# PSUM merged into one tensor of two parity halves shared by the row and column products, with the schedule of four of the five engines rebuilt around pairs of steps

A Trainium2 kernel in raw Bass, reviewed for correctness before it was run.

## The reference

~~~python
import numpy as np
import jax
import jax.numpy as jnp
def _softmax(x, axis=-1):
    return jax.nn.softmax(x, axis=axis)
def _gelu(x):
    return jax.nn.gelu(x, approximate=True)
def _silu(x):
    return jax.nn.silu(x)
def _sigmoid(x):
    return jax.nn.sigmoid(x)
def _layernorm(x, axis=-1, eps=1e-5):
    m = jnp.mean(x, axis=axis, keepdims=True)
    v = jnp.var(x, axis=axis, keepdims=True)
    return (x - m) / jnp.sqrt(v + eps)
def _scatter_add(tgt, idx, src, axis=0):
    return tgt.at[idx].add(src)
def _segment_sum(src, seg, n):
    return jax.ops.segment_sum(src, seg, n)
kernel_name = 'mk_conv_preact_d1_conv_nchw384_946706'
def setup_inputs(seed: int = 0):
    np.random.seed(seed)
    _w = jnp.asarray
    def _rec_inputs():
        import jax
        import jax.numpy as jnp
        _gk = jax.random.key(seed)
        x = -4.65e-05 + 0.9999 * jax.random.normal(jax.random.fold_in(_gk, 1), (32, 384, 64, 64), jnp.float32)
        return x
    x = _rec_inputs()
    def _L0_conv_setup():
        import jax, jax.numpy as jnp
        from jax import lax
        import numpy as np
        H, W = (64, 64)
        K = 5
        SIGMA = 0.5
        CHAN_PER_POS = 8
        INIT_STRIDE = 16
        BATCH = 32
        def _num_offsets(h, w, s):
            ny = (h - s) // s * 2 + 1
            nx = (w - s) // s * 2 + 1
            return (ny, nx, ny * nx - 1)
        def _displace(x, off_int):
            _, _, _, h, w = x.shape
            def shift_one(xp, dxy):
                dx, dy = (dxy[0], dxy[1])
                ys = jnp.arange(h) - dy
                xs = jnp.arange(w) - dx
                ym = (ys >= 0) & (ys < h)
                xm = (xs >= 0) & (xs < w)
                ysc = jnp.clip(ys, 0, h - 1)
                xsc = jnp.clip(xs, 0, w - 1)
                out = xp[:, :, ysc][:, :, :, xsc]
                return out * (ym[:, None] & xm[None, :]).astype(xp.dtype)
            return jax.vmap(shift_one, in_axes=(1, 0), out_axes=1)(x, off_int)
        key = jax.random.key(seed)
        k1, k2 = jax.random.split(key)
        ny, nx, npos = _num_offsets(H, W, INIT_STRIDE)
        C = npos * CHAN_PER_POS
        x = jax.random.normal(k1, (BATCH, C, H, W), dtype=jnp.float32)
        offs = []
        for ih in range(-(ny // 2), ny // 2 + 1):
            for iw in range(-(nx // 2), nx // 2 + 1):
                if ih == 0 and iw == 0:
                    continue
                offs.append([iw * INIT_STRIDE, ih * INIT_STRIDE])
        offset = jnp.asarray(np.array(offs, dtype=np.float32))
        offset = offset + jax.random.uniform(k2, offset.shape, dtype=jnp.float32, minval=-0.4, maxval=0.4)
        return {'x': x, 'offset': offset}
    _L0_conv_all = _L0_conv_setup()
    _L0_conv_in = {k: v for k, v in _L0_conv_all.items() if k in ('offset', )}
    del _L0_conv_all
    return {
        "x": x,
        "L0_conv_offset": _L0_conv_in["offset"],
    }
def reference(x, L0_conv_offset):
    import jax
    import jax.numpy as jnp
    def _L0_conv_ref(x, offset):
        import jax, jax.numpy as jnp
        from jax import lax
        import numpy as np
        H, W = (64, 64)
        K = 5
        SIGMA = 0.5
        CHAN_PER_POS = 8
        INIT_STRIDE = 16
        BATCH = 32
        def _num_offsets(h, w, s):
            ny = (h - s) // s * 2 + 1
            nx = (w - s) // s * 2 + 1
            return (ny, nx, ny * nx - 1)
        def _displace(x, off_int):
            _, _, _, h, w = x.shape
            def shift_one(xp, dxy):
                dx, dy = (dxy[0], dxy[1])
                ys = jnp.arange(h) - dy
                xs = jnp.arange(w) - dx
                ym = (ys >= 0) & (ys < h)
                xm = (xs >= 0) & (xs < w)
                ysc = jnp.clip(ys, 0, h - 1)
                xsc = jnp.clip(xs, 0, w - 1)
                out = xp[:, :, ysc][:, :, :, xsc]
                return out * (ym[:, None] & xm[None, :]).astype(xp.dtype)
            return jax.vmap(shift_one, in_axes=(1, 0), out_axes=1)(x, off_int)
        B, C, h, w = x.shape
        P = offset.shape[0]
        cpp = C // P
        off_round = jnp.round(offset)
        off_int = off_round.astype(jnp.int32)
        disp = _displace(x.reshape(B, P, cpp, h, w), off_int).reshape(B, C, h, w)
        sub = offset - lax.stop_gradient(off_round)
        c = K // 2
        jj, ii = jnp.meshgrid(jnp.arange(K, dtype=jnp.float32) - c, jnp.arange(K, dtype=jnp.float32) - c, indexing='xy')
        field = jnp.stack([jj, ii], axis=-1)
        d = field[None] + sub[:, None, None, :]
        kernel = jnp.exp(-jnp.sum(d * d, axis=-1) / (2.0 * SIGMA ** 2))
        kernel = kernel / jnp.sum(kernel, axis=(1, 2), keepdims=True)
        kw = jnp.repeat(kernel, cpp, axis=0)[:, None]
        out = lax.conv_general_dilated(disp, kw, window_strides=(1, 1), padding=[(c, c), (c, c)], feature_group_count=C, dimension_numbers=('NCHW', 'OIHW', 'NCHW'))
        return out
    def _gn(v, G=32, eps=1e-5):
        B_, C_, H_, W_ = v.shape
        g = v.reshape(B_, G, C_ // G, H_, W_)
        m = jnp.mean(g, axis=(2, 3, 4), keepdims=True)
        s = jnp.var(g, axis=(2, 3, 4), keepdims=True)
        return ((g - m) / jnp.sqrt(s + eps)).reshape(v.shape)
    def _ln_c(v, eps=1e-6):
        m = jnp.mean(v, axis=1, keepdims=True)
        s = jnp.var(v, axis=1, keepdims=True)
        return (v - m) / jnp.sqrt(s + eps)
    def _ln_t(v, eps=1e-5):
        m = jnp.mean(v, axis=-1, keepdims=True)
        s = jnp.var(v, axis=-1, keepdims=True)
        return (v - m) / jnp.sqrt(s + eps)
    def _to_tokens(v):
        B_, C_, H_, W_ = v.shape
        return v.reshape(B_, C_, H_ * W_).transpose(0, 2, 1)
    def _from_tokens(t, like):
        B_, C_, H_, W_ = like.shape
        return t.transpose(0, 2, 1).reshape(B_, C_, H_, W_)
    x = x + _L0_conv_ref(_gn(x), L0_conv_offset)
    return x
_drawn_inputs = setup_inputs
def setup_inputs(seed=0):
    import zlib
    import numpy as np
    out = dict(_drawn_inputs(seed))
    spreads = {}
    factors = {}
    for name, (base, spread) in spreads.items():
        noise = np.random.default_rng([zlib.crc32(name.encode()), seed]).standard_normal(out[name].shape)
        drawn = base * np.exp(spread * noise) if base else spread * noise
        out[name] = jnp.asarray(drawn.astype(out[name].dtype))
    for name, factor in factors.items():
        out[name] = (out[name] * factor).astype(out[name].dtype)
    return out
~~~

## The kernel before

This version passed the check below.

~~~python
import concourse.bass as bass
from concourse import mybir
from contextlib import ExitStack
F32 = mybir.dt.float32
I32 = mybir.dt.int32
ALU = mybir.AluOpType
ACT = mybir.ActivationFunctionType
AX = mybir.AxisListType
BATCH, CH, HW = 32, 384, 64
P = 128
POSITIONS = 48
B = 2
LANES = 4
R = 4
BLOCKS = HW // R
SUPER = 24
NSUPER = CH // SUPER
Q = SUPER // LANES
POS = 3
QP = Q // POS
GROUPS = 2
QG = Q // GROUPS
ROW = R * HW
STEP = Q * ROW
HALF = QG * ROW
CHUNK = 2 * ROW
CHUNKS = QG
STEPS = BATCH // B
TOTAL = NSUPER * STEPS
SLOTS = 16
PAIR = 2
LEAD = 2
AHEAD = PAIR * (LEAD + 1)
RING = 4
BEHIND = 2
KINDS = R + 1
TAPS = 5
EPS = 1e-5
ROUND = 12582912.0
FAR = 200.0
OUT = 1024.0
def displaced_conv(nc: bass.Bass, x: bass.AP, offset: bass.AP, out: bass.AP):
    def tiled(a):
        return a.rearrange("(m b) (s q a) (h r) w -> m b s (a h) q (r w)", b=B, s=NSUPER, q=Q, a=LANES, r=R)
    x_t, out_t = tiled(x), tiled(out)
    off_row = offset.rearrange("(o p) k -> o (p k)", o=1)
    with ExitStack() as ctx:
        def sb(name, shape, dt=F32):
            return ctx.enter_context(nc.sbuf_tensor(name, shape, dt))
        def sem(name):
            return ctx.enter_context(nc.semaphore(name))
        xin = sb("xin", [P, SLOTS, Q, ROW])
        norm = sb("norm", [P, 2, R, Q * HW])
        y = sb("y", [P, 2, POS, R, LANES, 32])
        stats = sb("stats", [P, RING, PAIR, CHUNKS, 3 * GROUPS])
        summands = sb("summands", [P, PAIR, CHUNKS, 3 * GROUPS])
        both = sb("both", [P, 2, PAIR * GROUPS, 3])
        mean_sq = sb("mean_sq", [P, 2, PAIR * GROUPS])
        minus_mean = sb("minus_mean", [P, 2, PAIR * GROUPS])
        inner = sb("inner", [P, 2, PAIR * GROUPS])
        spread = sb("spread", [P, 2, PAIR * GROUPS])
        var = sb("var", [P, 2, PAIR * GROUPS])
        rstd = sb("rstd", [P, 2, PAIR * GROUPS])
        bias = sb("bias", [P, 2, PAIR * GROUPS])
        mhalf = sb("mhalf", [P, PAIR * GROUPS])
        ones = sb("ones", [P, P])
        next_ay = sb("next_ay", [P, POS, R, P])
        ay = sb("ay", [P, POS, R, P])
        ax = sb("ax", [P, POS, HW])
        lane_i = sb("lane_i", [P, 1], I32)
        lane = sb("lane", [P, 1])
        half_lane = sb("half_lane", [P, 1])
        low_a = sb("low_a", [P, 1])
        low = sb("low", [P, 1])
        image = sb("image", [P, 1])
        same = sb("same", [P, B])
        back = sb("back", [P, 1])
        column_i = sb("column_i", [P, P // B, B], I32)
        column = sb("column", [P, P // B, B])
        grid_i = sb("grid_i", [P, KINDS, HW], I32)
        grid = sb("grid", [P, KINDS, HW])
        src_i = sb("src_i", [P, KINDS], I32)
        src = sb("src", [P, KINDS])
        off = sb("off", [P, POSITIONS, 2])
        offc = sb("offc", [P, POSITIONS, 2])
        rnd_a = sb("rnd_a", [P, POSITIONS, 2])
        rnd = sb("rnd", [P, POSITIONS, 2])
        sub = sb("sub", [P, POSITIONS, 2])
        tap = sb("tap", [P, TAPS, POSITIONS * 2])
        tap_sq = sb("tap_sq", [P, TAPS, POSITIONS * 2])
        tap_e = sb("tap_e", [P, TAPS, POSITIONS * 2])
        tap_sum = sb("tap_sum", [P, POSITIONS, 2])
        tap_inv = sb("tap_inv", [P, POSITIONS, 2])
        shift5 = sb("shift5", [P, POSITIONS, KINDS])
        sub5 = sb("sub5", [P, POSITIONS, KINDS])
        gain = sb("gain", [P, POSITIONS])
        place5 = sb("place5", [P, POSITIONS, KINDS])
        ok_lo = sb("ok_lo", [P, POSITIONS, KINDS])
        ok_hi = sb("ok_hi", [P, POSITIONS, KINDS])
        valid5 = sb("valid5", [P, POSITIONS, KINDS])
        far5 = sb("far5", [P, POSITIONS, KINDS])
        place = sb("place", [P, POSITIONS, KINDS])
        t_int = sb("t_int", [P, POS, KINDS, HW])
        t_full = sb("t_full", [P, POS, KINDS, HW])
        t_isq = sb("t_isq", [P, POS, KINDS, HW])
        t_fsq = sb("t_fsq", [P, POS, KINDS, HW])
        t_exp = sb("t_exp", [P, POS, KINDS, HW])
        t_msk = sb("t_msk", [P, POS, KINDS, HW])
        next_ax = sb("next_ax", [P, POS, HW])
        yp = ctx.enter_context(nc.psum_tensor("yp", [P, LANES, 512], F32))
        xp = ctx.enter_context(nc.psum_tensor("xp", [P, 4, 2, ROW], F32))
        loaded = [sem(f"loaded{i}") for i in range(SLOTS)]
        stored = [sem(f"stored{i}") for i in range(SLOTS)]
        off_loaded = sem("off_loaded")
        bn_done = sem("bn_done")
        summands_free = sem("summands_free")
        copied = sem("copied")
        first_summands = sem("first_summands")
        summands_ready = sem("summands_ready")
        stat_summed = sem("stat_summed")
        first_sums = sem("first_sums")
        sums_ready = sem("sums_ready")
        small = sem("small")
        coef_ready = sem("coef_ready")
        norm0_ready = sem("norm0_ready")
        norm1_ready = sem("norm1_ready")
        norm1_free = sem("norm1_free")
        y_done = sem("y_done")
        y_ready = sem("y_ready")
        x_started = sem("x_started")
        x_done = sem("x_done")
        result0_ready = sem("result0_ready")
        result1_ready = sem("result1_ready")
        consts = sem("consts")
        filled = sem("filled")
        shifts = sem("shifts")
        prep = sem("prep")
        taps_sq = sem("taps_sq")
        taps_exp = sem("taps_exp")
        dist_ready = sem("dist_ready")
        sq_ready = sem("sq_ready")
        exp_ready = sem("exp_ready")
        made = sem("made")
        next_ax_ready = sem("next_ax_ready")
        next_ay_ready = sem("next_ay_ready")
        mats_ready = [sem(f"mats{k}_ready") for k in range(POS)]
        ax_ready = sem("ax_ready")
        block = ctx.enter_context(nc.Block())
        SMALLS = 6
        ADDS = 2
        PAIRS = TOTAL // PAIR
        SPARE = 2
        IOTAS = 2 * LANES + 1 + LANES + 2 * 2
        FILLS = 2
        def run(step):
            def superblock(c, head=False, tail=False):
                for s in range(STEPS):
                    step(c, s, head, tail)
            superblock(0, head=True)
            with nc_engine[0].Fori(1, NSUPER - 1) as c:
                superblock(c)
            superblock(NSUPER - 1, tail=True)
        nc_engine = [None]
        @block.sync
        def _(sync):
            sync.dma_start(off[:, :, :], off_row.to_broadcast([P, 2 * POSITIONS])).then_inc(off_loaded, 16)
            def load(c, s):
                for b in range(B):
                    sync.dma_start(xin[b:P:B, s], x_t[s, b, c]).then_inc(loaded[s], 16)
            for s in range(SLOTS):
                load(0, s)
            with sync.Fori(1, NSUPER) as c:
                for s in range(SLOTS):
                    sync.wait_ge(stored[s], 16 * B * c)
                    load(c, s)
            for s in range(SLOTS):
                sync.wait_ge(stored[s], 16 * B * NSUPER)
        @block.gpsimd
        def _(pool):
            nc_engine[0] = pool
            for a in range(LANES):
                rows = slice(32 * a, 32 * a + 32)
                pool.iota(grid_i[rows, 0:R, :], pattern=[[1, R], [-1, R], [-R, BLOCKS]], base=0,
                          channel_multiplier=R // B).then_inc(consts, 1)
                pool.iota(src_i[rows, 0:R], pattern=[[1, R]], base=0, channel_multiplier=R // B).then_inc(consts, 1)
                pool.iota(lane_i[rows], pattern=[[0, 1]], base=0, channel_multiplier=1).then_inc(consts, 1)
            pool.wait_ge(consts, 3 * LANES)
            pool.iota(column_i[:], pattern=[[0, P // B], [1, B]], base=0, channel_multiplier=0).then_inc(consts, 1)
            pool.wait_ge(consts, 3 * LANES + 1)
            for q in range(QP):
                rows = slice(64 * q, 64 * q + 64)
                pool.iota(grid_i[rows, R:KINDS, :], pattern=[[0, 1], [-1, HW]], base=0,
                          channel_multiplier=1).then_inc(consts, 1)
                pool.iota(src_i[rows, R:KINDS], pattern=[[0, 1]], base=0, channel_multiplier=1).then_inc(consts, 1)
            pool.wait_ge(consts, IOTAS)
            pool.memset(mhalf[:, :], -0.5).then_inc(filled, 1)
            def whole_distances(c):
                if c is 0:
                    pool.wait_ge(shifts, 1)
                else:
                    pool.wait_ge(made, c)
                pool.tensor_tensor(t_int[:], grid[:, None, :, :].to_broadcast([P, POS, KINDS, HW]),
                                   place[:, bass.ds(POS * c, POS), :].unsqueeze(3).to_broadcast([P, POS, KINDS, HW]),
                                   ALU.add).then_inc(dist_ready, 1)
            def full_distances(c):
                pool.wait_ge(dist_ready, 2 * c + 1)
                pool.tensor_tensor(t_full[:], t_int[:],
                                   sub5[:, bass.ds(POS * c, POS), :].unsqueeze(3).to_broadcast([P, POS, KINDS, HW]),
                                   ALU.add).then_inc(dist_ready, 1)
            def column_matrices(c):
                pool.wait_ge(made, c + 1)
                if c is not 0:
                    pool.wait_ge(ax_ready, STEPS * c)
                pool.tensor_tensor(next_ax[:], t_msk[:, :, R, :],
                                   gain[:, bass.ds(POS * c, POS)].unsqueeze(2).to_broadcast([P, POS, HW]),
                                   ALU.mult).then_inc(next_ax_ready, 1)
            def make_summands(pair, j, early=False):
                pool.wait_ge(bn_done, PAIR * CHUNKS * (pair + 1))
                if pair is not 0:
                    pool.wait_ge(stat_summed, pair)
                pool.sem_inc(summands_free, 1)
                source = stats[:, j].rearrange("p t n (g f) -> p (t n g) f", f=3)
                target = summands[:].rearrange("p t n (g f) -> p (t n g) f", f=3)
                pool.tensor_scalar(target[:, :, 1:3], source[:, :, 1:3], 1.0, 0.0, ALU.mult, ALU.add).then_inc(copied, 1)
                pool.wait_ge(copied, pair + 1)
                ready = pool.tensor_tensor(target[:, :, 0:1], source[:, :, 1:2], source[:, :, 1:2], ALU.mult)
                if early:
                    ready.then_inc(first_summands, 1)
                else:
                    ready.then_inc(summands_ready, PAIR)
            def coefficients(pair, v, early=False, used=True):
                mean = both[:, v, :, 1]
                if early:
                    pool.wait_ge(first_sums, pair + 1)
                else:
                    pool.wait_ge(sums_ready, PAIR * (pair - 1))
                if used:
                    pool.wait_ge(norm0_ready, PAIR * (pair - 1))
                    pool.wait_ge(norm1_ready, PAIR * (pair - 1))
                pool.tensor_tensor(mean_sq[:, v], mean, mean, ALU.mult).then_inc(small, 1)
                pool.tensor_scalar(minus_mean[:, v], mean, -1.0, 0.0, ALU.mult, ALU.add).then_inc(small, 1)
                pool.tensor_scalar(inner[:, v], both[:, v, :, 2], 2.0 / CHUNK, EPS, ALU.mult,
                                   ALU.add).then_inc(small, 1)
                pool.wait_ge(small, SMALLS * pair + 3)
                pool.tensor_tensor(spread[:, v], inner[:, v], both[:, v, :, 0], ALU.add).then_inc(small, 1)
                pool.wait_ge(small, SMALLS * pair + 4)
                pool.tensor_tensor(var[:, v], spread[:, v], mean_sq[:, v], ALU.subtract).then_inc(small, 1)
                pool.wait_ge(small, SMALLS * pair + 5)
                pool.tensor_tensor(rstd[:, v], var[:, v], mhalf[:, :], ALU.pow).then_inc(small, 1)
                pool.wait_ge(small, SMALLS * pair + 6)
                pool.tensor_tensor(bias[:, v], minus_mean[:, v], rstd[:, v], ALU.mult).then_inc(coef_ready, 1)
            def normalise(t, s, pair, first=False):
                pool.wait_ge(coef_ready, pair + 1)
                if not first:
                    pool.wait_ge(y_done, t - 1)
                pool.sem_inc(norm1_free, 1)
                cv, col = s // PAIR % 2, GROUPS * (s % PAIR) + 1
                cols = slice(QG * HW, 2 * QG * HW)
                pool.tensor_scalar(norm[:, s % 2, :, cols].rearrange("p r (q w) -> p q r w", w=HW),
                                   xin[:, s, QG:].rearrange("p q (r w) -> p q r w", w=HW),
                                   rstd[:, cv, col:col + 1], bias[:, cv, col:col + 1],
                                   ALU.mult, ALU.add).then_inc(norm1_ready, 1)
            whole_distances(0)
            full_distances(0)
            make_summands(0, 0, early=True)
            coefficients(0, 0, early=True, used=False)
            normalise(0, 0, 0, first=True)
            column_matrices(0)
            make_summands(1, 1, early=True)
            def step(c, s, head, tail):
                t, p = STEPS * c + s, STEPS // PAIR * c + s // PAIR
                if not (tail and s == STEPS - 1):
                    normalise(t + 1, (s + 1) % STEPS, STEPS // PAIR * c + (s + 1) // PAIR, first=head and s == 0)
                if head and s == 0:
                    coefficients(1, 1, early=True, used=False)
                if not (tail and s // PAIR + LEAD >= STEPS // PAIR):
                    if s % PAIR == 0:
                        make_summands(p + LEAD, (s // PAIR + LEAD) % RING)
                    else:
                        coefficients(p + LEAD, (s // PAIR + LEAD) % 2)
                if not tail:
                    if s == 2:
                        whole_distances(c + 1)
                    if s == 4:
                        full_distances(c + 1)
                    if s == 10:
                        column_matrices(c + 1)
            run(step)
        @block.vector
        def _(dve):
            nc_engine[0] = dve
            n = [0]
            def own(ins):
                n[0] += 1
                ins.then_inc(prep, 1)
            def settle():
                dve.wait_ge(prep, n[0])
            def tsc(o, i, s1, s2, op0, op1):
                own(nc.vector.tensor_scalar(o, i, s1, s2, op0, op1))
            def shift_and_fraction():
                dve.wait_ge(consts, IOTAS)
                own(nc.vector.tensor_copy(lane[:], lane_i[:]))
                own(nc.vector.tensor_copy(column[:], column_i[:]))
                own(nc.vector.tensor_copy(grid[:], grid_i[:]))
                own(nc.vector.tensor_copy(src[:], src_i[:]))
                settle()
                tsc(half_lane[:], lane[:], 0.5, -0.25, ALU.mult, ALU.add)
                settle()
                tsc(low_a[:], half_lane[:], ROUND, 0.0, ALU.add, ALU.add)
                settle()
                tsc(low[:], low_a[:], -ROUND, 0.0, ALU.add, ALU.add)
                settle()
                own(nc.vector.scalar_tensor_tensor(out=image[:], in0=low[:], scalar=-2.0, in1=lane[:],
                                                   op0=ALU.mult, op1=ALU.add))
                settle()
                own(nc.vector.tensor_copy(same[:, 1:2], image[:]))
                tsc(same[:, 0:1], image[:], -1.0, 1.0, ALU.mult, ALU.add)
                tsc(back[:], image[:], -float(R // B), 0.0, ALU.mult, ALU.add)
                settle()
                nc.vector.tensor_scalar(ones[:].rearrange("p (n b) -> p n b", b=B), column[:], image[:, 0:1],
                                        1.0 / (CHUNKS * P // B), ALU.is_equal, ALU.mult).then_inc(filled, 1)
                tsc(grid[:, 0:R], grid[:, 0:R], back[:, 0:1], 0.0, ALU.add, ALU.add)
                tsc(src[:, 0:R], src[:, 0:R], back[:, 0:1], 0.0, ALU.add, ALU.add)
                dve.wait_ge(off_loaded, 16)
                tsc(offc[:], off[:], FAR, -FAR, ALU.min, ALU.max)
                settle()
                tsc(rnd_a[:], offc[:], ROUND, 0.0, ALU.add, ALU.add)
                settle()
                tsc(rnd[:], rnd_a[:], -ROUND, 0.0, ALU.add, ALU.add)
                settle()
                own(nc.vector.tensor_tensor(sub[:], offc[:], rnd[:], ALU.subtract))
                for kind in range(KINDS):
                    own(nc.vector.tensor_copy(shift5[:, :, kind], rnd[:, :, 1 if kind < R else 0]))
                settle()
                for kind in range(KINDS):
                    own(nc.vector.tensor_copy(sub5[:, :, kind], sub[:, :, 1 if kind < R else 0]))
                for k in range(TAPS):
                    tsc(tap[:, k, :], sub[:].rearrange("p n k -> p (n k)"), float(k - TAPS // 2), 0.0, ALU.add, ALU.add)
                own(nc.vector.tensor_tensor(place5[:], shift5[:],
                                            src[:, None, :].to_broadcast([P, POSITIONS, KINDS]), ALU.add))
                settle()
                nc.vector.engine_nop().then_inc(taps_sq, 1)
                tsc(ok_lo[:], place5[:], 0.0, 0.0, ALU.is_ge, ALU.add)
                tsc(ok_hi[:], place5[:], float(HW - 1), 0.0, ALU.is_le, ALU.add)
                settle()
                own(nc.vector.tensor_tensor(valid5[:], ok_lo[:], ok_hi[:], ALU.mult))
                settle()
                tsc(far5[:], valid5[:], -OUT, OUT, ALU.mult, ALU.add)
                settle()
                own(nc.vector.tensor_tensor(place[:], shift5[:], far5[:], ALU.add))
                settle()
                nc.vector.engine_nop().then_inc(shifts, 1)
            def gain_sums():
                dve.wait_ge(taps_exp, 1)
                own(nc.vector.tensor_reduce(tap_sum[:].rearrange("p n k -> p (n k)"),
                                            tap_e[:].rearrange("p t m -> p m t"), AX.X, ALU.add))
            def all_gains():
                settle()
                own(nc.vector.reciprocal(tap_inv[:], tap_sum[:]))
                settle()
                own(nc.vector.tensor_tensor(gain[:], tap_inv[:, :, 0], tap_inv[:, :, 1], ALU.mult))
                settle()
            def values(c):
                dve.wait_ge(exp_ready, c + 1)
                if c is not 0:
                    dve.wait_ge(next_ax_ready, c)
                    dve.wait_ge(next_ay_ready, B * c)
                nc.vector.scalar_tensor_tensor(out=t_msk[:].rearrange("p a k w -> p (a k w)"),
                                               in0=t_isq[:].rearrange("p a k w -> p (a k w)"), scalar=4.0,
                                               in1=t_exp[:].rearrange("p a k w -> p (a k w)"),
                                               op0=ALU.is_le, op1=ALU.mult).then_inc(made, 1)
            def swap_rows(c):
                if c is not 0:
                    dve.wait_ge(y_done, STEPS * c)
                dve.wait_ge(next_ay_ready, B * (c + 1))
                for k in range(POS):
                    nc.vector.tensor_copy(ay[:, k], next_ay[:, k]).then_inc(mats_ready[k], STEPS)
            def swap_columns(c):
                dve.wait_ge(next_ax_ready, c + 1)
                if c is not 0:
                    dve.wait_ge(x_done, ADDS * STEPS * c)
                nc.vector.tensor_copy(ax[:], next_ax[:]).then_inc(ax_ready, STEPS)
            def statistics(c, s, n, pair=None):
                if n == 0:
                    dve.wait_ge(loaded[s], 16 * B * (c + 1))
                if pair is not None:
                    if isinstance(pair, int) and pair < RING + LEAD:
                        dve.wait_ge(first_summands, pair - RING + 1)
                    else:
                        dve.wait_ge(summands_ready, PAIR * (pair - RING + 1 - LEAD))
                nc.vector.bn_stats(stats[:, s // PAIR % RING, s % PAIR, n, :],
                                   xin[:, s].rearrange("p (g q) f -> p q f g", g=GROUPS)[:, n]).then_inc(bn_done, 1)
            def sums(pair, v, early=False, read=False):
                if read:
                    dve.wait_ge(coef_ready, pair - 1)
                dve.wait_ge(stat_summed, pair + 1)
                ready = nc.vector.tensor_reduce(
                    both[:, v].rearrange("p (t g) f -> p t (g f)", t=PAIR),
                    xp[:, 3, 1, 0:PAIR * GROUPS * 9].rearrange("p (t n e) -> p t e n", t=PAIR, n=CHUNKS), AX.X, ALU.add)
                if early:
                    ready.then_inc(first_sums, 1)
                else:
                    ready.then_inc(sums_ready, PAIR)
            def add_x(t, s, part):
                dve.wait_ge(x_done, ADDS * t + part + 1)
                if part == 0:
                    at = xin[:, s, 4:6, :]
                    nc.vector.tensor_tensor(at, xp[:, 2:4, 0], at, ALU.add).then_inc(result0_ready, 1)
                else:
                    at = xin[:, s, 0:4, :].rearrange("p (k h) f -> p h k f", h=QP)
                    nc.vector.tensor_tensor(at, xp[:, 0:2], at, ALU.add).then_inc(result1_ready, 1)
            def all_statistics(s):
                for part in range(CHUNKS):
                    statistics(0, s, part)
            shift_and_fraction()
            nc.vector.engine_nop().then_inc(result0_ready, SPARE)
            nc.vector.engine_nop().then_inc(result1_ready, SPARE)
            all_statistics(0)
            all_statistics(1)
            gain_sums()
            sums(0, 0, early=True)
            all_gains()
            values(0)
            all_statistics(2)
            swap_columns(0)
            swap_rows(0)
            all_statistics(3)
            sums(1, 1, early=True)
            all_statistics(4)
            all_statistics(5)
            def step(c, s, head, tail):
                t, p = STEPS * c + s, STEPS // PAIR * c + s // PAIR
                start = head and s == 0
                far = (s + AHEAD) % STEPS
                c_far = c + (s + AHEAD) // STEPS
                more = not (tail and s + AHEAD >= STEPS)
                s_old = (s - 1) % SLOTS
                ring_used = far % PAIR == 0 and not (head and s + AHEAD < PAIR * RING)
                if more:
                    statistics(c_far, far, 0, p + LEAD + 1 if ring_used else None)
                    statistics(c_far, far, 1)
                if s == STEPS - 1 and not tail:
                    swap_rows(c + 1)
                if not start:
                    add_x(t - 1, s_old, 0)
                if more:
                    statistics(c_far, far, 2)
                if not start:
                    add_x(t - 1, s_old, 1)
                if s == 0 and not head:
                    swap_columns(c)
                if s % PAIR == 0 and not (tail and s // PAIR + LEAD >= STEPS // PAIR):
                    sums(p + LEAD, (s // PAIR + LEAD) % 2, read=True)
                if not tail and s == 9:
                    values(c + 1)
            run(step)
            for part in range(ADDS):
                add_x(TOTAL - 1, STEPS - 1, part)
        @block.scalar
        def _(act):
            nc_engine[0] = act
            act.wait_ge(taps_sq, 1)
            nc.scalar.activation(tap_sq[:], tap[:], ACT.Square).then_inc(taps_sq, 1)
            act.wait_ge(taps_sq, 2)
            nc.scalar.activation(tap_e[:], tap_sq[:], ACT.Exp, scale=-2.0).then_inc(taps_exp, 1)
            def square(c, part):
                source, target = ((t_int, t_isq), (t_full, t_fsq))[part]
                act.wait_ge(dist_ready, 2 * c + part + 1)
                nc.scalar.activation(target[:], source[:], ACT.Square).then_inc(sq_ready, 1)
            def exponential(c):
                act.wait_ge(sq_ready, 2 * c + 2)
                nc.scalar.activation(t_exp[:], t_fsq[:], ACT.Exp, scale=-2.0).then_inc(exp_ready, 1)
            def fill_rows(c, part):
                if part == 0:
                    act.wait_ge(made, c + 1)
                    if c is not 0:
                        act.wait_ge(mats_ready[POS - 1], STEPS * c)
                nc.scalar.activation(next_ay[:].rearrange("p n r (m b) -> p n (r m) b", b=B)[:, :, :, part],
                                     t_msk[:, :, 0:R].rearrange("p n r m -> p n (r m)"), ACT.Identity,
                                     scale=same[:, part:part + 1]).then_inc(next_ay_ready, 1)
            def normalise(t, s, pair, first):
                act.wait_ge(coef_ready, pair + 1)
                if not first:
                    act.wait_ge(y_done, t - 1)
                cv, col = s // PAIR % 2, GROUPS * (s % PAIR)
                cols = slice(0, QG * HW)
                nc.scalar.activation(norm[:, s % 2, :, cols].rearrange("p r (q w) -> p q r w", w=HW),
                                     xin[:, s, 0:QG].rearrange("p q (r w) -> p q r w", w=HW),
                                     ACT.Identity, bias=bias[:, cv, col:col + 1],
                                     scale=rstd[:, cv, col:col + 1]).then_inc(norm0_ready, 1)
            def copy_y(t, v, first):
                act.wait_ge(y_done, t + 1)
                if not first:
                    act.wait_ge(x_done, ADDS * (t - 1))
                nc.scalar.activation(y[:, v].rearrange("p k r a m -> p a (k r) m"),
                                     yp[:, :, 0:POS * P].rearrange("p a (n m) -> p a n m", m=32),
                                     ACT.Copy).then_inc(y_ready, 1)
            square(0, 0)
            square(0, 1)
            exponential(0)
            act.wait_ge(filled, FILLS)
            for part in range(B):
                fill_rows(0, part)
            normalise(0, 0, 0, True)
            def store(c, s, t):
                act.wait_ge(result0_ready, SPARE + t + 1)
                act.wait_ge(result1_ready, SPARE + t + 1)
                for b in range(B):
                    act.dma_start(out_t[s, b, c], xin[b:P:B, s]).then_inc(stored[s], 16)
            def step(c, s, head, tail):
                t = STEPS * c + s
                if not (tail and s == STEPS - 1):
                    normalise(t + 1, (s + 1) % STEPS, STEPS // PAIR * c + (s + 1) // PAIR, head and s == 0)
                copy_y(t, s % 2, head and s <= 1)
                if s >= BEHIND:
                    store(c, s - BEHIND, t - BEHIND)
                elif not head:
                    store(c - 1, s - BEHIND + STEPS, t - BEHIND)
                if not tail:
                    if s == 4:
                        square(c + 1, 0)
                    if s == 6:
                        square(c + 1, 1)
                    if s == 7:
                        exponential(c + 1)
                    if 10 <= s < 10 + B:
                        fill_rows(c + 1, s - 10)
            run(step)
            for s in range(STEPS - BEHIND, STEPS):
                store(NSUPER - 1, s, TOTAL - STEPS + s)
        @block.tensor
        def _(pe):
            def sum_stats():
                nc.tensor.matmul(xp[:, 3, 1, 0:PAIR * GROUPS * 9], ones[:, :],
                                 summands[:].rearrange("p t n s -> p (t n s)"),
                                 start=True, stop=True).then_inc(stat_summed, 1)
            def y_product(k, v):
                for r in range(R):
                    for a in range(LANES):
                        rows = slice(32 * a, 32 * a + 32)
                        last = nc.tensor.matmul(yp[:, a, P * k:P * (k + 1)], norm[rows, v, r, P * k:P * (k + 1)],
                                                ay[rows, k, r, :], start=(r == 0), stop=(r == R - 1))
                if k == POS - 1:
                    last.then_inc(y_done, 1)
            def x_product(k, v):
                for r in range(R):
                    for h, m in ((0, 0), (1, 0), (0, 1), (1, 1)):
                        rows, outs = slice(64 * h, 64 * h + 64), slice(64 * m, 64 * m + 64)
                        last = nc.tensor.matmul(xp[outs, 2 * (k // 2) + h, k % 2, HW * r:HW * (r + 1)],
                                                y[rows, v, k, r].rearrange("p a m -> p (a m)")[:, outs], ax[rows, k],
                                                start=True, stop=True)
                if k > 0:
                    last.then_inc(x_done, 1)
            def x_products(v, results):
                pe.sem_inc(x_started, 1)
                x_product(2, v)
                pe.wait_ge(result1_ready, results)
                pe.sem_inc(x_started, 1)
                x_product(0, v)
                x_product(1, v)
            def begin_y(number, evicted):
                if evicted is not None:
                    pe.wait_ge(y_ready, evicted)
                pe.wait_ge(norm0_ready, number)
                pe.wait_ge(mats_ready[0], number)
                y_product(0, 0)
            def two_steps(one, head=False, more=True, last=False):
                two, three = one + 1, one + 2
                if not isinstance(one, int):
                    two, three = pe.snap(two), pe.snap(three)
                pe.wait_ge(norm1_ready, one)
                pe.wait_ge(mats_ready[1], one)
                y_product(1, 0)
                pe.wait_ge(mats_ready[2], one)
                y_product(2, 0)
                if not head:
                    pe.wait_ge(result0_ready, one)
                    x_products(1, one)
                    if more:
                        pe.wait_ge(summands_ready, one)
                        pe.wait_ge(result0_ready, two)
                        sum_stats()
                pe.wait_ge(y_ready, one)
                pe.wait_ge(norm0_ready, two)
                y_product(0, 1)
                pe.wait_ge(norm1_ready, two)
                y_product(1, 1)
                y_product(2, 1)
                if head:
                    pe.wait_ge(first_summands, LEAD)
                    sum_stats()
                    pe.wait_ge(first_sums, LEAD)
                    pe.wait_ge(summands_ready, one)
                    sum_stats()
                if more:
                    pe.wait_ge(sums_ready, one)
                pe.wait_ge(ax_ready, one)
                pe.wait_ge(result0_ready, two)
                x_products(0, two)
                if not last:
                    begin_y(three, two)
            pe.wait_ge(filled, FILLS)
            pe.wait_ge(first_summands, 1)
            sum_stats()
            begin_y(1, None)
            two_steps(1, head=True)
            with pe.Fori(PAIR + 1, PAIR * (PAIRS - LEAD) + 1, PAIR) as one:
                two_steps(one)
            for p in range(PAIRS - LEAD, PAIRS):
                two_steps(PAIR * p + 1, more=False, last=p == PAIRS - 1)
            pe.wait_ge(y_ready, TOTAL)
            pe.wait_ge(result0_ready, TOTAL + 1)
            x_products(1, TOTAL + 1)
_INS = ["x", "L0_conv_offset"]
def kernel(**inputs):
    import numpy as _np
    import concourse.bacc as _bacc
    from concourse import mybir as _mybir
    from concourse.bass_utils import run_bass_kernel_spmd as _run
    nc = _bacc.Bacc("TRN2", target_bir_lowering=False, num_devices=1)
    arrays, args = {}, []
    for name in _INS:
        a = _np.ascontiguousarray(inputs[name])
        arrays[f"in_{name}_dram"] = a
        args.append(nc.dram_tensor(f"in_{name}_dram", a.shape, _mybir.dt.from_np(a.dtype), kind="ExternalInput").ap())
    args.append(nc.dram_tensor("out_dram", (BATCH, CH, HW, HW), F32, kind="ExternalOutput").ap())
    displaced_conv(nc, *args)
    r = _run(nc, [arrays], core_ids=[0])
    return r.results[0]["out_dram"]
~~~

## The change

The change gives each step parity four PSUM banks. A step's row product and its column product both use the banks of its own parity, so the row product of the odd step can run while ScalarE evicts the even step's result. The pair sums for the group statistics move to a spare strip of one bank. Normalisation now runs two steps ahead and statistics eight steps ahead. VectorE adds a step's result within that step, and the preparation of the next superblock moves to new step numbers.

~~~diff
--- before.py
+++ after.py
@@ -29,9 +29,9 @@
 TOTAL = NSUPER * STEPS
 SLOTS = 16
 PAIR = 2
 LEAD = 2
-AHEAD = PAIR * (LEAD + 1)
+AHEAD = PAIR * (LEAD + 2)
 RING = 4
 BEHIND = 2
 KINDS = R + 1
 TAPS = 5
@@ -106,10 +106,10 @@
         t_fsq = sb("t_fsq", [P, POS, KINDS, HW])
         t_exp = sb("t_exp", [P, POS, KINDS, HW])
         t_msk = sb("t_msk", [P, POS, KINDS, HW])
         next_ax = sb("next_ax", [P, POS, HW])
-        yp = ctx.enter_context(nc.psum_tensor("yp", [P, LANES, 512], F32))
-        xp = ctx.enter_context(nc.psum_tensor("xp", [P, 4, 2, ROW], F32))
+        ps = ctx.enter_context(nc.psum_tensor("ps", [P, 2, LANES, 512], F32))
+        SUMS = slice(POS * P, POS * P + PAIR * GROUPS * 9)
         loaded = [sem(f"loaded{i}") for i in range(SLOTS)]
         stored = [sem(f"stored{i}") for i in range(SLOTS)]
         off_loaded = sem("off_loaded")
         bn_done = sem("bn_done")
@@ -148,9 +148,9 @@
         block = ctx.enter_context(nc.Block())
         SMALLS = 6
         ADDS = 2
         PAIRS = TOTAL // PAIR
-        SPARE = 2
+        SPARE = 1
         IOTAS = 2 * LANES + 1 + LANES + 2 * 2
         FILLS = 2
         def run(step):
             def superblock(c, head=False, tail=False):
@@ -263,28 +263,28 @@
             whole_distances(0)
             full_distances(0)
             make_summands(0, 0, early=True)
             coefficients(0, 0, early=True, used=False)
-            normalise(0, 0, 0, first=True)
+            for s in range(PAIR):
+                normalise(s, s, 0, first=True)
             column_matrices(0)
             make_summands(1, 1, early=True)
+            coefficients(1, 1, early=True, used=False)
             def step(c, s, head, tail):
                 t, p = STEPS * c + s, STEPS // PAIR * c + s // PAIR
-                if not (tail and s == STEPS - 1):
-                    normalise(t + 1, (s + 1) % STEPS, STEPS // PAIR * c + (s + 1) // PAIR, first=head and s == 0)
-                if head and s == 0:
-                    coefficients(1, 1, early=True, used=False)
+                if not (tail and s + PAIR >= STEPS):
+                    normalise(t + PAIR, (s + PAIR) % STEPS, STEPS // PAIR * c + (s + PAIR) // PAIR)
                 if not (tail and s // PAIR + LEAD >= STEPS // PAIR):
                     if s % PAIR == 0:
                         make_summands(p + LEAD, (s // PAIR + LEAD) % RING)
                     else:
                         coefficients(p + LEAD, (s // PAIR + LEAD) % 2)
                 if not tail:
-                    if s == 2:
+                    if s == 3:
                         whole_distances(c + 1)
-                    if s == 4:
+                    if s == 5:
                         full_distances(c + 1)
-                    if s == 10:
+                    if s == 12:
                         column_matrices(c + 1)
             run(step)
         @block.vector
         def _(dve):
@@ -395,21 +395,22 @@
                     dve.wait_ge(coef_ready, pair - 1)
                 dve.wait_ge(stat_summed, pair + 1)
                 ready = nc.vector.tensor_reduce(
                     both[:, v].rearrange("p (t g) f -> p t (g f)", t=PAIR),
-                    xp[:, 3, 1, 0:PAIR * GROUPS * 9].rearrange("p (t n e) -> p t e n", t=PAIR, n=CHUNKS), AX.X, ALU.add)
+                    ps[:, 0, 3, SUMS].rearrange("p (t n e) -> p t e n", t=PAIR, n=CHUNKS), AX.X, ALU.add)
                 if early:
                     ready.then_inc(first_sums, 1)
                 else:
                     ready.then_inc(sums_ready, PAIR)
             def add_x(t, s, part):
                 dve.wait_ge(x_done, ADDS * t + part + 1)
                 if part == 0:
                     at = xin[:, s, 4:6, :]
-                    nc.vector.tensor_tensor(at, xp[:, 2:4, 0], at, ALU.add).then_inc(result0_ready, 1)
+                    nc.vector.tensor_tensor(at, ps[:, s % 2, 2:4, 0:ROW], at, ALU.add).then_inc(result0_ready, 1)
                 else:
                     at = xin[:, s, 0:4, :].rearrange("p (k h) f -> p h k f", h=QP)
-                    nc.vector.tensor_tensor(at, xp[:, 0:2], at, ALU.add).then_inc(result1_ready, 1)
+                    nc.vector.tensor_tensor(at, ps[:, s % 2, 0:2].rearrange("p h (k f) -> p h k f", k=2), at,
+                                            ALU.add).then_inc(result1_ready, 1)
             def all_statistics(s):
                 for part in range(CHUNKS):
                     statistics(0, s, part)
             shift_and_fraction()
@@ -421,42 +422,34 @@
             sums(0, 0, early=True)
             all_gains()
             values(0)
             all_statistics(2)
+            all_statistics(3)
             swap_columns(0)
             swap_rows(0)
-            all_statistics(3)
             sums(1, 1, early=True)
-            all_statistics(4)
-            all_statistics(5)
+            for s in range(2 * PAIR, AHEAD):
+                all_statistics(s)
             def step(c, s, head, tail):
                 t, p = STEPS * c + s, STEPS // PAIR * c + s // PAIR
-                start = head and s == 0
-                far = (s + AHEAD) % STEPS
-                c_far = c + (s + AHEAD) // STEPS
-                more = not (tail and s + AHEAD >= STEPS)
-                s_old = (s - 1) % SLOTS
-                ring_used = far % PAIR == 0 and not (head and s + AHEAD < PAIR * RING)
-                if more:
-                    statistics(c_far, far, 0, p + LEAD + 1 if ring_used else None)
-                    statistics(c_far, far, 1)
-                if s == STEPS - 1 and not tail:
+                if s == STEPS - PAIR and not tail:
                     swap_rows(c + 1)
-                if not start:
-                    add_x(t - 1, s_old, 0)
-                if more:
-                    statistics(c_far, far, 2)
-                if not start:
-                    add_x(t - 1, s_old, 1)
-                if s == 0 and not head:
-                    swap_columns(c)
-                if s % PAIR == 0 and not (tail and s // PAIR + LEAD >= STEPS // PAIR):
-                    sums(p + LEAD, (s // PAIR + LEAD) % 2, read=True)
-                if not tail and s == 9:
-                    values(c + 1)
+                for part in range(ADDS):
+                    add_x(t, s, part)
+                if s % PAIR == 0:
+                    if not (tail and s // PAIR + LEAD >= STEPS // PAIR):
+                        sums(p + LEAD, (s // PAIR + LEAD) % 2, read=True)
+                else:
+                    if s == STEPS - 1 and not tail:
+                        swap_columns(c + 1)
+                    if not (tail and s + AHEAD >= STEPS):
+                        for f in (s - 1 + AHEAD, s + AHEAD):
+                            statistics(c + f // STEPS, f % STEPS, 0, p + AHEAD // PAIR if f % PAIR == 0 else None)
+                            statistics(c + f // STEPS, f % STEPS, 1)
+                            statistics(c + f // STEPS, f % STEPS, 2)
+                    if s == 11 and not tail:
+                        values(c + 1)
             run(step)
-            for part in range(ADDS):
-                add_x(TOTAL - 1, STEPS - 1, part)
         @block.scalar
         def _(act):
             nc_engine[0] = act
             act.wait_ge(taps_sq, 1)
@@ -492,126 +485,119 @@
                 act.wait_ge(y_done, t + 1)
                 if not first:
                     act.wait_ge(x_done, ADDS * (t - 1))
                 nc.scalar.activation(y[:, v].rearrange("p k r a m -> p a (k r) m"),
-                                     yp[:, :, 0:POS * P].rearrange("p a (n m) -> p a n m", m=32),
+                                     ps[:, v, :, 0:POS * P].rearrange("p a (n m) -> p a n m", m=32),
                                      ACT.Copy).then_inc(y_ready, 1)
             square(0, 0)
             square(0, 1)
             exponential(0)
             act.wait_ge(filled, FILLS)
             for part in range(B):
                 fill_rows(0, part)
-            normalise(0, 0, 0, True)
+            for s in range(PAIR):
+                normalise(s, s, 0, True)
             def store(c, s, t):
                 act.wait_ge(result0_ready, SPARE + t + 1)
                 act.wait_ge(result1_ready, SPARE + t + 1)
                 for b in range(B):
                     act.dma_start(out_t[s, b, c], xin[b:P:B, s]).then_inc(stored[s], 16)
             def step(c, s, head, tail):
                 t = STEPS * c + s
-                if not (tail and s == STEPS - 1):
-                    normalise(t + 1, (s + 1) % STEPS, STEPS // PAIR * c + (s + 1) // PAIR, head and s == 0)
                 copy_y(t, s % 2, head and s <= 1)
                 if s >= BEHIND:
                     store(c, s - BEHIND, t - BEHIND)
                 elif not head:
                     store(c - 1, s - BEHIND + STEPS, t - BEHIND)
+                if not (tail and s + PAIR >= STEPS):
+                    normalise(t + PAIR, (s + PAIR) % STEPS, STEPS // PAIR * c + (s + PAIR) // PAIR, False)
                 if not tail:
-                    if s == 4:
+                    if s == 5:
                         square(c + 1, 0)
-                    if s == 6:
+                    if s == 7:
                         square(c + 1, 1)
-                    if s == 7:
+                    if s == 9:
                         exponential(c + 1)
-                    if 10 <= s < 10 + B:
-                        fill_rows(c + 1, s - 10)
+                    if s == 13:
+                        for part in range(B):
+                            fill_rows(c + 1, part)
             run(step)
             for s in range(STEPS - BEHIND, STEPS):
                 store(NSUPER - 1, s, TOTAL - STEPS + s)
         @block.tensor
         def _(pe):
             def sum_stats():
-                nc.tensor.matmul(xp[:, 3, 1, 0:PAIR * GROUPS * 9], ones[:, :],
+                nc.tensor.matmul(ps[:, 0, 3, SUMS], ones[:, :],
                                  summands[:].rearrange("p t n s -> p (t n s)"),
                                  start=True, stop=True).then_inc(stat_summed, 1)
             def y_product(k, v):
                 for r in range(R):
                     for a in range(LANES):
                         rows = slice(32 * a, 32 * a + 32)
-                        last = nc.tensor.matmul(yp[:, a, P * k:P * (k + 1)], norm[rows, v, r, P * k:P * (k + 1)],
+                        last = nc.tensor.matmul(ps[:, v, a, P * k:P * (k + 1)], norm[rows, v, r, P * k:P * (k + 1)],
                                                 ay[rows, k, r, :], start=(r == 0), stop=(r == R - 1))
                 if k == POS - 1:
                     last.then_inc(y_done, 1)
-            def x_product(k, v):
-                for r in range(R):
-                    for h, m in ((0, 0), (1, 0), (0, 1), (1, 1)):
-                        rows, outs = slice(64 * h, 64 * h + 64), slice(64 * m, 64 * m + 64)
-                        last = nc.tensor.matmul(xp[outs, 2 * (k // 2) + h, k % 2, HW * r:HW * (r + 1)],
-                                                y[rows, v, k, r].rearrange("p a m -> p (a m)")[:, outs], ax[rows, k],
-                                                start=True, stop=True)
-                if k > 0:
-                    last.then_inc(x_done, 1)
-            def x_products(v, results):
-                pe.sem_inc(x_started, 1)
-                x_product(2, v)
-                pe.wait_ge(result1_ready, results)
-                pe.sem_inc(x_started, 1)
-                x_product(0, v)
-                x_product(1, v)
-            def begin_y(number, evicted):
-                if evicted is not None:
-                    pe.wait_ge(y_ready, evicted)
+            def x_products(v):
+                for k in (2, 0, 1):
+                    for r in range(R):
+                        for h, m in ((0, 0), (1, 0), (0, 1), (1, 1)):
+                            rows, outs = slice(64 * h, 64 * h + 64), slice(64 * m, 64 * m + 64)
+                            at = ROW * (k % 2) + HW * r
+                            last = nc.tensor.matmul(ps[outs, v, 2 * (k // 2) + h, at:at + HW],
+                                                    y[rows, v, k, r].rearrange("p a m -> p (a m)")[:, outs], ax[rows, k],
+                                                    start=True, stop=True)
+                    if k > 0:
+                        last.then_inc(x_done, 1)
+            def begin_even(number):
                 pe.wait_ge(norm0_ready, number)
                 pe.wait_ge(mats_ready[0], number)
                 y_product(0, 0)
-            def two_steps(one, head=False, more=True, last=False):
+            def two_steps(one, more=True, last=False):
                 two, three = one + 1, one + 2
                 if not isinstance(one, int):
                     two, three = pe.snap(two), pe.snap(three)
                 pe.wait_ge(norm1_ready, one)
                 pe.wait_ge(mats_ready[1], one)
                 y_product(1, 0)
                 pe.wait_ge(mats_ready[2], one)
                 y_product(2, 0)
-                if not head:
-                    pe.wait_ge(result0_ready, one)
-                    x_products(1, one)
-                    if more:
-                        pe.wait_ge(summands_ready, one)
-                        pe.wait_ge(result0_ready, two)
-                        sum_stats()
-                pe.wait_ge(y_ready, one)
+                pe.wait_ge(result0_ready, one)
+                pe.wait_ge(result1_ready, one)
                 pe.wait_ge(norm0_ready, two)
                 y_product(0, 1)
                 pe.wait_ge(norm1_ready, two)
                 y_product(1, 1)
                 y_product(2, 1)
-                if head:
-                    pe.wait_ge(first_summands, LEAD)
+                pe.wait_ge(ax_ready, one)
+                pe.wait_ge(y_ready, one)
+                pe.sem_inc(x_started, 1)
+                x_products(0)
+                if more:
+                    pe.wait_ge(summands_ready, one)
+                    pe.wait_ge(result0_ready, two)
                     sum_stats()
-                    pe.wait_ge(first_sums, LEAD)
-                    pe.wait_ge(summands_ready, one)
-                    sum_stats()
-                if more:
-                    pe.wait_ge(sums_ready, one)
-                pe.wait_ge(ax_ready, one)
-                pe.wait_ge(result0_ready, two)
-                x_products(0, two)
+                pe.wait_ge(y_ready, two)
+                pe.sem_inc(x_started, 1)
+                x_products(1)
                 if not last:
-                    begin_y(three, two)
+                    pe.wait_ge(result0_ready, two)
+                    pe.wait_ge(result1_ready, two)
+                    if more:
+                        pe.wait_ge(sums_ready, one)
+                    begin_even(three)
             pe.wait_ge(filled, FILLS)
             pe.wait_ge(first_summands, 1)
             sum_stats()
-            begin_y(1, None)
-            two_steps(1, head=True)
-            with pe.Fori(PAIR + 1, PAIR * (PAIRS - LEAD) + 1, PAIR) as one:
+            pe.wait_ge(first_sums, 1)
+            pe.wait_ge(first_summands, 2)
+            sum_stats()
+            pe.wait_ge(first_sums, 2)
+            begin_even(1)
+            with pe.Fori(1, PAIR * (PAIRS - LEAD) + 1, PAIR) as one:
                 two_steps(one)
             for p in range(PAIRS - LEAD, PAIRS):
                 two_steps(PAIR * p + 1, more=False, last=p == PAIRS - 1)
-            pe.wait_ge(y_ready, TOTAL)
-            pe.wait_ge(result0_ready, TOTAL + 1)
-            x_products(1, TOTAL + 1)
 _INS = ["x", "L0_conv_offset"]
 def kernel(**inputs):
     import numpy as _np
     import concourse.bacc as _bacc
~~~

## The check

The check is the build for the chip, then a run in the instruction-level simulator with its race detector on. The run must end, and the outputs must be finite and agree with the reference within bounds. The ways it can end:

A. it passes
B. a data race: two accesses to the same memory (SBUF, PSUM or DRAM) that nothing orders, a PSUM bank conflict among them
C. a semaphore race: a wait that different increments can meet, or an increment or clear that is not ordered with a wait and can change what the wait sees
D. deadlock or hang: instructions wait on each other for ever, whether the build finds the cycle, the simulator stops, or the run times out
E. NaN or inf turns up in an output or on the way
F. wrong values: finite, but they differ from the reference by more than the check allows
G. a read of memory that was never written or still holds another tile's data, or an access out of bounds
H. the build refuses the kernel: no space, an operand or instruction that the hardware rules do not allow, or a check of the builder such as low-precision accumulation
I. the chip stops the program with an error

## The review, before the run

Notation: pair p holds steps 2p and 2p+1, and `one` = 2p+1.

**PSUM layout.** `ps` is 2·4·512 fp32, or 16 KiB per partition, which is exactly eight banks. Row products use columns 0:384 of banks (v, 0..3). Column products use 0:512 of banks (v, 0..1) and 0:256 of banks (v, 2..3). `SUMS` is 384:420 of bank (0,3), so no bytes overlap. The Trainium skill's PSUM page says a starting matmul clears written bits over its whole bank. No accumulation group is open across a `sum_stats()` or another product, because each `y_product` runs all R passes before the next.

**Bank reuse, the riskiest part.** With SPARE = 1, `result0_ready` reaches t+2 after `add_x(t, ., 0)`; `result1_ready` does the same for part 1.
- Writing v=1 (`y_product(0, 1)`) waits both results ≥ 2p+1, so `add_x(2p-1)` is done. For p=0 the spare covers it.
- `x_products(0)` waits `y_ready` ≥ one, so ScalarE has left v=0. `x_products(1)` waits ≥ two.
- `sum_stats()` in bank (0,3) waits `result0_ready` ≥ two, so part 0 of `add_x(2p)` has read banks 2 and 3. Part 1 reads banks 0 and 1.
- `begin_even(three)` waits both results ≥ two and `sums_ready` ≥ one. `sums(p+2)` brings that semaphore to 2p+2, from 2p. Without `more` there is no sum to protect.
- Part 0 reads banks 2 and 3 while k=0 and k=1 write banks 0 and 1. ScalarE and VectorE never hold the same bank: `copy_y(2p+2)` needs `y_done`, which follows `begin_even`.
- Different row tiles write different banks in both products.

**Startup.** TensorE sums pairs 0 and 1, waiting `first_sums` 1 then 2 before `begin_even(1)`. Statistics 2 and 3 now precede `swap_columns(0)`, so `make_summands(1)` has its 12 `bn_done`. Pool's `column_matrices(0)` comes earlier in its stream, so VectorE's swap does not wait in a cycle. `normalise(0)` and `normalise(1)` need only `coef_ready` 1.

**Statistics ring.** Pair p+4 overwrites slot p%4. Pairs 4 and 5 wait `first_summands` 1 and 2. Later pairs wait `summands_ready` ≥ 2(p-1), the value after `make_summands(p)`. Slots 4..7 are preloaded. Step 7 of the tail issues 14 and 15, the last ones.

**norm, y and coefficients.** `normalise(t+2)` waits `y_done` ≥ t+1, the last reader of that parity. `copy_y(t)` waits `x_done` ≥ 2(t-1). `coefficients(p+2)` waits norm0 and norm1 ≥ 2p+2, and `sums` waits `coef_ready` ≥ pair-1.

**Superblock turnover.** This deserves the least trust.
- `swap_rows(c+1)` sits before `add_x` of step 14 and waits `y_done` ≥ 16(c+1). The row product of step 15 needs only `add_x` of step 13 and norms issued in step 13. `fill_rows` also runs in ScalarE step 13, after `values` in VectorE step 11, so there is no cycle.
- `begin_even` of the next superblock needs `mats_ready[0]` ≥ 16(c+1)+1, which only the swap supplies.
- `swap_columns(c+1)` follows `add_x` of step 15, so `x_done` ≥ 32(c+1) already holds. Pool's `column_matrices` in step 12 needs `values` from VectorE step 11.
- Distances at Pool steps 3 and 5 precede squares at ScalarE steps 5 and 7, the exponential at 9 and `values` at 11.

**Slots and stores.** Statistics at t+8 need the store of t-8, issued at ScalarE step t-6. `store` waits SPARE+t+1 = t+2 on both results. The final two stores and the final adds match TOTAL.

**Loop counts.** The Fori covers p = 0..125. The unrolled tail covers 126 and 127 with `more=False`, matching VectorE and Pool, which stop at `s // PAIR + LEAD >= 8`. Each step gives two `x_done` (k=2, then k=1).

**Shapes and numerics.** Part 1's `p h (k f)` view matches `at = ROW * (k % 2) + HW * r`. `SUMS` is 36 = 2·3·6. The arithmetic is unchanged.

Chances: A 0.88, B 0.04, C 0.01, D 0.03, E 0.005, F 0.015, G 0.005, H 0.01, I 0.005.
Forecast: A

## The result

The version passed the check. It also gave the right result on a Trainium2 chip.

## Why

The version passed the simulator with its race detector, and it gave the right result on the chip. No run with a part left out is shown. The orderings below are read from the code, and the slips named are "not run". Step numbers follow t, except under **Change of superblock**, where they are s inside superblock c, and trip p of TensorE's loop has `one` = 2p+1.

**Odd half of `ps`.** Row and column products of one parity now share four banks.
- `y_product(0, 1)` writes the odd half after `pe.wait_ge(result0_ready, one)` and the same wait on `result1_ready`.
- After `add_x(t)` both counts are `SPARE + t + 1` = t+2. The value 2p+1 therefore means that step 2p-1 has been read out.
- In trip 0 the wait for 1 is met by the spare alone.
- With SPARE left at 2, step 2p-2 would already meet the wait, and TensorE could write banks VectorE still reads.
- With no spare count at all, trip 0 would hang. On TensorE the wait stands before `x_products(0)`, and `add_x(0)` needs that product.

**Even half and the strip for the sums.** `SUMS` has its own columns, but it lies in bank (0,3), so disjoint columns do not suffice. The Trainium skill's PSUM page counts collisions by bank and quadrant.
- `sum_stats()` waits `result0_ready` for `two` = 2p+2. Part 0 of `add_x(2p)`, the reader of banks 2 and 3, is then done. Without this wait the matmul could meet that read.
- `begin_even(three)` waits both results for `two`, and `sums_ready` for `one`. That semaphore goes from 2p to 2p+2 with `sums(p+2)`. No other wait before `begin_even` covers that read of bank (0,3).

**Row product to column product.** They use different row tiles on the same banks. `y_product` sends tile a to bank a. `x_products` sends 64-row tile h to banks h and 2+h. `pe.wait_ge(y_ready, one)` and `pe.wait_ge(y_ready, two)` stand between them, and ScalarE raises `y_ready` only after it has waited for `y_done`. In each bank a row product runs its four passes without another `start=True` to that bank in between, so no open sum loses its written bits.

**`norm`, `y` and the statistics ring.**
- `normalise(t+2)` waits `y_done` ≥ t+1, so step t, the last reader of that parity, is done.
- `copy_y(t)` waits `x_done` ≥ 2(t-1), so step t-2 is done.
- Statistics of pair p+4 reuse the slot of pair p. They wait `summands_ready` ≥ 2(p-1), the value after `make_summands(p)`. Pairs 4 and 5 use `first_summands` 1 and 2 instead.

**Change of superblock.** `swap_rows(c + 1)` stands at the head of VectorE step 14 and waits `y_done` ≥ 16(c+1).
- The row product of step 15 waits for results 16c+15, which `add_x` of step 13 supplies. That add stands before the swap in VectorE's order.
- `norm` for step 15 comes from step 13 of ScalarE and Pool. Pool's step 13 stands behind `column_matrices` of step 12, which waits for `values` of VectorE step 11.
- Had the swap stood at the head of step 13, VectorE would wait there for a row product that waits for the add behind it: a deadlock.

**Not settled.** The runs do not show which waits are needed and which are spare. Nothing in the printed code waits on `x_started`, `norm1_free` or `summands_free`, so their purpose stays open. No timing is shown, so whether the new schedule is faster is unknown.

## On a chip

The check counts a PSUM bank conflict among the data races, and it reported none. On a chip two engines that meet in one bank and quadrant raise, by the Trainium skill's PSUM page, an error status and can get wrong data. Here the chip gave the right result, but how often it was run is not shown.

## The review in hindsight

The forecast was right. The deciding step was the count under "Bank reuse", where SPARE = 1 was turned into `result0_ready` = t+2 and compared with each wait for `one` and `two`. The turnover paragraph closed the other real risk by placing `swap_rows(c+1)` against `add_x` of step 13.

One step was thinner than it looks. "Different row tiles write different banks in both products" covers tiles inside one product only. From a row product to the column product after it, the same bank does change row tile: bank (0,1) goes from tile a=1 to tile h=1. The waits on `y_ready`, which the review had already listed, stand between the two products, and the Trainium skill's PSUM page gives this conflict as measured between row tiles of one tiling mode, while here 32-row tiles change to 64-row tiles. It did not say so.

## What to carry to other kernels

When two products are merged into one set of PSUM banks, list every writer and reader per bank, not per column range, and find for each handover the semaphore value that proves the previous user is done. Recount any initial credit on a semaphore, such as SPARE, against the first trip and against a middle trip: one too many can free the buffer early, one too few can hang the start. When work moves to other step numbers, place each wait in its engine's code order and check that what it waits for does not depend on something behind it.
